# Pacing the per-chunk source-row gathers in the GpSimd program with a small fill and a self-wait

A Trainium2 kernel in raw Bass, reviewed for correctness before it was run.

## The reference

~~~python
import numpy as np
import jax
import jax.numpy as jnp
def _softmax(x, axis=-1):
    return jax.nn.softmax(x, axis=axis)
def _gelu(x):
    return jax.nn.gelu(x, approximate=True)
def _silu(x):
    return jax.nn.silu(x)
def _sigmoid(x):
    return jax.nn.sigmoid(x)
def _layernorm(x, axis=-1, eps=1e-05):
    m = jnp.mean(x, axis=axis, keepdims=True)
    v = jnp.var(x, axis=axis, keepdims=True)
    return (x - m) / jnp.sqrt(v + eps)
def _scatter_add(tgt, idx, src, axis=0):
    return tgt.at[idx].add(src)
def _segment_sum(src, seg, n):
    return jax.ops.segment_sum(src, seg, n)
kernel_name = 'mk_gps_d1_gnn_r8_133619'
def setup_inputs(seed: int=0):
    np.random.seed(seed)
    _w = jnp.asarray
    def _rec_inputs():
        import jax
        import jax.numpy as jnp
        _gk = jax.random.key(seed)
        x = -0.0002117 + 1 * jax.random.normal(jax.random.fold_in(_gk, 1), (12500, 256), jnp.float32)
        _s = jax.random.randint(jax.random.fold_in(_gk, 2), (100000,), 0, 12500, jnp.int32)
        _d = jax.random.randint(jax.random.fold_in(_gk, 3), (100000,), 0, 12500, jnp.int32)
        _loop = jnp.arange(12500, dtype=jnp.int32)
        src = jnp.concatenate([_s, _d, _loop])
        dst = jnp.concatenate([_d, _s, _loop])
        _o = jnp.argsort(dst, stable=True)
        src = src[_o]
        dst = dst[_o]
        edge_weight = jax.random.uniform(jax.random.fold_in(_gk, 12), (212500,), jnp.float32, 0.0, 0.03125)
        return (x, src, dst, edge_weight)
    x, src, dst, edge_weight = _rec_inputs()
    def _L0_gnn_setup():
        import jax, jax.numpy as jnp
        import numpy as np
        N_NODES = 12500
        N_EDGES = 400000
        DIM = 256
        LEAKY_SLOPE = 0.2
        EPS = 1e-12
        key = jax.random.key(seed)
        ks = jax.random.split(key, 8)
        embeddings = jax.random.normal(ks[0], (N_NODES, DIM), dtype=jnp.float32)
        edge_src = jax.random.randint(ks[1], (N_EDGES,), 0, N_NODES, dtype=jnp.int32)
        edge_dst = jax.random.randint(ks[2], (N_EDGES,), 0, N_NODES, dtype=jnp.int32)
        edge_val = jax.random.uniform(ks[3], (N_EDGES,), dtype=jnp.float32) / 32.0
        scale = 1.0 / np.sqrt(DIM)
        W1 = jax.random.normal(ks[4], (DIM, DIM), dtype=jnp.float32) * scale
        b1 = jax.random.normal(ks[5], (DIM,), dtype=jnp.float32) * 0.01
        W2 = jax.random.normal(ks[6], (DIM, DIM), dtype=jnp.float32) * scale
        b2 = jax.random.normal(ks[7], (DIM,), dtype=jnp.float32) * 0.01
        return {'embeddings': embeddings, 'edge_src': edge_src, 'edge_dst': edge_dst, 'edge_val': edge_val, 'W1': W1, 'b1': b1, 'W2': W2, 'b2': b2}
    _L0_gnn_all = _L0_gnn_setup()
    _L0_gnn_in = {k: v for k, v in _L0_gnn_all.items() if k in ('W1', 'b1', 'W2', 'b2')}
    del _L0_gnn_all
    def _L0_mix_setup():
        import jax, jax.numpy as jnp
        import numpy as np
        MIDC = 256
        HEADS = 8
        HEADC = MIDC // HEADS
        EPS = 1e-05
        def _ln(x, gamma, beta):
            mu = jnp.mean(x, axis=-1, keepdims=True)
            var = jnp.var(x, axis=-1, keepdims=True)
            return (x - mu) * jax.lax.rsqrt(var + EPS) * gamma + beta
        key = jax.random.key(seed)
        ks = jax.random.split(key, 8)
        B, HW, C = (8, 512, MIDC)
        s = 1.0 / np.sqrt(C)
        return {'x': jax.random.normal(ks[0], (B, HW, C), jnp.float32), 'w_qkv': jax.random.normal(ks[1], (C, 3 * C), jnp.float32) * s, 'b_qkv': jnp.zeros((3 * C,), jnp.float32), 'kln_g': jnp.ones((HEADC,), jnp.float32), 'kln_b': jnp.zeros((HEADC,), jnp.float32), 'vln_g': jnp.ones((HEADC,), jnp.float32), 'vln_b': jnp.zeros((HEADC,), jnp.float32), 'w1': jax.random.normal(ks[2], (C, C), jnp.float32) * s, 'b1': jnp.zeros((C,), jnp.float32), 'w2': jax.random.normal(ks[3], (C, C), jnp.float32) * s, 'b2': jnp.zeros((C,), jnp.float32)}
    _L0_mix_all = _L0_mix_setup()
    _L0_mix_in = {k: v for k, v in _L0_mix_all.items() if k in ('w_qkv', 'b_qkv', 'kln_g', 'kln_b', 'vln_g', 'vln_b', 'w1', 'b1', 'w2', 'b2')}
    del _L0_mix_all
    def _L0_ffn_setup():
        import math
        import jax, jax.numpy as jnp
        import numpy as np
        CAPACITY_FACTOR = 1.25
        key = jax.random.key(seed)
        ks = jax.random.split(key, 5)
        B, L, D, F, E = (8, 1024, 256, 1024, 8)
        h = jax.random.normal(ks[0], (B, L, D), dtype=jnp.float32)
        gate_w = jax.random.normal(ks[1], (D, E), dtype=jnp.float32) * 0.02
        gate_b = jnp.zeros((E,), dtype=jnp.float32)
        w1 = jax.random.normal(ks[2], (E, D, F), dtype=jnp.float32) * (1.0 / math.sqrt(D))
        b1 = jnp.zeros((E, F), dtype=jnp.float32)
        w2 = jax.random.normal(ks[3], (E, F, D), dtype=jnp.float32) * (1.0 / math.sqrt(F))
        b2 = jnp.zeros((E, D), dtype=jnp.float32)
        return {'h': h, 'gate_w': gate_w, 'gate_b': gate_b, 'w1': w1, 'b1': b1, 'w2': w2, 'b2': b2}
    _L0_ffn_all = _L0_ffn_setup()
    _L0_ffn_in = {k: v for k, v in _L0_ffn_all.items() if k in ('gate_w', 'gate_b', 'w1', 'b1', 'w2', 'b2')}
    del _L0_ffn_all
    return {'x': x, 'src': src, 'dst': dst, 'edge_weight': edge_weight, 'L0_gnn_W1': _L0_gnn_in['W1'], 'L0_gnn_b1': _L0_gnn_in['b1'], 'L0_gnn_W2': _L0_gnn_in['W2'], 'L0_gnn_b2': _L0_gnn_in['b2'], 'L0_mix_w_qkv': _L0_mix_in['w_qkv'], 'L0_mix_b_qkv': _L0_mix_in['b_qkv'], 'L0_mix_kln_g': _L0_mix_in['kln_g'], 'L0_mix_kln_b': _L0_mix_in['kln_b'], 'L0_mix_vln_g': _L0_mix_in['vln_g'], 'L0_mix_vln_b': _L0_mix_in['vln_b'], 'L0_mix_w1': _L0_mix_in['w1'], 'L0_mix_b1': _L0_mix_in['b1'], 'L0_mix_w2': _L0_mix_in['w2'], 'L0_mix_b2': _L0_mix_in['b2'], 'L0_ffn_gate_w': _L0_ffn_in['gate_w'], 'L0_ffn_gate_b': _L0_ffn_in['gate_b'], 'L0_ffn_w1': _L0_ffn_in['w1'], 'L0_ffn_b1': _L0_ffn_in['b1'], 'L0_ffn_w2': _L0_ffn_in['w2'], 'L0_ffn_b2': _L0_ffn_in['b2']}
def reference(x, src, dst, edge_weight, L0_gnn_W1, L0_gnn_b1, L0_gnn_W2, L0_gnn_b2, L0_mix_w_qkv, L0_mix_b_qkv, L0_mix_kln_g, L0_mix_kln_b, L0_mix_vln_g, L0_mix_vln_b, L0_mix_w1, L0_mix_b1, L0_mix_w2, L0_mix_b2, L0_ffn_gate_w, L0_ffn_gate_b, L0_ffn_w1, L0_ffn_b1, L0_ffn_w2, L0_ffn_b2):
    import jax
    import jax.numpy as jnp
    def _L0_gnn_ref(embeddings, edge_src, edge_dst, edge_val, W1, b1, W2, b2):
        import jax, jax.numpy as jnp
        import numpy as np
        N_NODES = 12500
        N_EDGES = 400000
        DIM = 256
        LEAKY_SLOPE = 0.2
        EPS = 1e-12
        ego_emb = embeddings @ W1.T + b1
        messages = edge_val[:, None] * embeddings[edge_src]
        neighbor_emb = jax.ops.segment_sum(messages, edge_dst, num_segments=embeddings.shape[0])
        interaction_emb = neighbor_emb * embeddings
        side_emb = (neighbor_emb + interaction_emb) @ W2.T + b2
        out = ego_emb + side_emb
        out = jnp.where(out >= 0, out, LEAKY_SLOPE * out)
        norm = jnp.sqrt(jnp.sum(out * out, axis=1, keepdims=True))
        return out / jnp.maximum(norm, EPS)
    def _L0_mix_ref(x, w_qkv, b_qkv, kln_g, kln_b, vln_g, vln_b, w1, b1, w2, b2):
        import jax, jax.numpy as jnp
        import numpy as np
        MIDC = 256
        HEADS = 8
        HEADC = MIDC // HEADS
        EPS = 1e-05
        def _ln(x, gamma, beta):
            mu = jnp.mean(x, axis=-1, keepdims=True)
            var = jnp.var(x, axis=-1, keepdims=True)
            return (x - mu) * jax.lax.rsqrt(var + EPS) * gamma + beta
        B, HW, C = x.shape
        bias = x
        qkv = (x @ w_qkv + b_qkv).reshape(B, HW, HEADS, 3 * HEADC)
        qkv = qkv.transpose(0, 2, 1, 3)
        q, k, v = jnp.split(qkv, 3, axis=-1)
        k = _ln(k, kln_g, kln_b)
        v = _ln(v, vln_g, vln_b)
        kv = jnp.einsum('bhnd,bhne->bhde', k, v) / HW
        out = jnp.einsum('bhnd,bhde->bhne', q, kv)
        out = out.transpose(0, 2, 1, 3).reshape(B, HW, C)
        ret = out + bias
        h = jax.nn.gelu(ret @ w1 + b1, approximate=False)
        return h @ w2 + b2 + bias
    def _L0_ffn_ref(h, gate_w, gate_b, w1, b1, w2, b2):
        import math
        import jax, jax.numpy as jnp
        import numpy as np
        CAPACITY_FACTOR = 1.25
        B, L, D = h.shape
        E = gate_w.shape[1]
        T = B * L
        C = max(1, math.ceil(CAPACITY_FACTOR * T / E))
        x = h.reshape(T, D)
        logits = x @ gate_w + gate_b
        probs = jax.nn.softmax(logits, axis=-1)
        idx = jnp.argmax(probs, axis=-1)
        prb = jnp.take_along_axis(probs, idx[:, None], axis=1)[:, 0]
        one_hot = jax.nn.one_hot(idx, E, dtype=jnp.float32)
        pos = (jnp.cumsum(one_hot, axis=0) * one_hot).sum(-1).astype(jnp.int32) - 1
        kept = pos < C
        pos_safe = jnp.where(kept, pos, C)
        buf = jnp.zeros((E, C, D), dtype=h.dtype).at[idx, pos_safe].set(x, mode='drop')
        hmid = jax.nn.relu(jnp.einsum('ecd,edf->ecf', buf, w1) + b1[:, None, :])
        ybuf = jnp.einsum('ecf,efd->ecd', hmid, w2) + b2[:, None, :]
        pos_g = jnp.minimum(pos, C - 1)
        y_tok = ybuf[idx, pos_g] * (prb * kept)[:, None]
        y = y_tok.reshape(B, L, D)
        y = jnp.nan_to_num(y, nan=0.0, posinf=10000.0, neginf=-10000.0)
        return y
    xn = _layernorm(x, axis=-1)
    x = x + _L0_gnn_ref(xn, src, dst, edge_weight, L0_gnn_W1, L0_gnn_b1, L0_gnn_W2, L0_gnn_b2) + _L0_mix_ref(xn[None], L0_mix_w_qkv, L0_mix_b_qkv, L0_mix_kln_g, L0_mix_kln_b, L0_mix_vln_g, L0_mix_vln_b, L0_mix_w1, L0_mix_b1, L0_mix_w2, L0_mix_b2)[0]
    x = x + _L0_ffn_ref(_layernorm(x, axis=-1)[None], L0_ffn_gate_w, L0_ffn_gate_b, L0_ffn_w1, L0_ffn_b1, L0_ffn_w2, L0_ffn_b2)[0]
    return x
_drawn_inputs = setup_inputs
def setup_inputs(seed=0):
    import zlib
    import numpy as np
    out = dict(_drawn_inputs(seed))
    spreads = {'L0_mix_b_qkv': (0.0, 0.1),
     'L0_mix_kln_g': (1.0, 0.6),
     'L0_mix_kln_b': (0.0, 0.39),
     'L0_mix_vln_g': (1.0, 0.547),
     'L0_mix_vln_b': (0.0, 0.36),
     'L0_mix_b1': (0.0, 0.1),
     'L0_mix_b2': (0.0, 0.1),
     'L0_ffn_gate_b': (0.0, 0.1),
     'L0_ffn_b1': (0.0, 0.8),
     'L0_ffn_b2': (0.0, 0.8)}
    factors = {'edge_weight': 8.0, 'L0_gnn_b1': 8.0, 'L0_gnn_W2': 8.0, 'L0_gnn_b2': 8.0}
    for name, (base, spread) in spreads.items():
        noise = np.random.default_rng([zlib.crc32(name.encode()), seed]).standard_normal(out[name].shape)
        drawn = base * np.exp(spread * noise) if base else spread * noise
        out[name] = jnp.asarray(drawn.astype(out[name].dtype))
    for name, factor in factors.items():
        out[name] = (out[name] * factor).astype(out[name].dtype)
    return out
~~~

## The kernel before

This version passed the check below.

Parts that the change does not touch are left out, as marked.

~~~python
import math
from contextlib import ExitStack
import concourse.bass as bass
from concourse import mybir
F32 = mybir.dt.float32
F32R = mybir.dt.float32r
I32 = mybir.dt.int32
ALU = mybir.AluOpType
ACT = mybir.ActivationFunctionType
AX = mybir.AxisListType
P = 128
GROUP = 4
WIN = 48
HALF = 64
MARGIN = 96
STEP = 16
WIDE = 500
EPS = 1e-5
NORM_EPS = 1e-12
LEAKY = 0.2
HEADC = 32
CAPACITY_FACTOR = 1.25
def build(nc, x, src, dst, weight, dst_grouped, gnn_w1t, gnn_b1, gnn_w2t, gnn_b2,
          wqt_bq, wkv, bkv, kv_gamma, kv_beta, mix_w1, mix_b1, mix_w2, mix_b2,
          gate_w, gate_b, ffn_w1, ffn_b1, ffn_w2, ffn_b2, out, edges):
    N, D = x.shape
    H = D // P
    T = -(-N // P)
    CHUNKS = src.shape[1]
    GROUPS = CHUNKS // GROUP
    PAIRS = GROUPS // 2
    NE = gate_w.shape[1]
    FF = ffn_w1.shape[2]
    FC = FF // P
    CAP = max(1, math.ceil(CAPACITY_FACTOR * N / NE))
    SLOT_TILES = -(-CAP // P)
    TABLE = NE * SLOT_TILES
    WIDE_WINDOWS = -(-N // WIDE)
    GE = 4
    EXPERT_W = H * FF + FC * D
    HID_W = FC * GE * P
    RT = 4
    RB = 7
    ACC_W = max(WIDE_WINDOWS * WIDE, T * P, N + WIN)
    HEADS = D // HEADC
    GP, GJ = dst_grouped.shape[0], dst_grouped.shape[1] // (GROUP * P)
# ... lines 47 to 51 left out
    with ctx:
        def sb(name, shape, dt=F32):
            return ctx.enter_context(nc.sbuf_tensor(name, shape, dt))
        def sem(name):
            return ctx.enter_context(nc.semaphore(name))
        def sems(name, n):
            return [sem(f"{name}{i}") for i in range(n)]
        xn_d = nc.dram_tensor("xn_scratch", [N, D], F32).ap()
        xnt_d = nc.dram_tensor("xnt_scratch", [H, P, T * P], F32).ap()
        h2_d = nc.dram_tensor("h2_scratch", [N, D], F32).ap()
        gmin_d = nc.dram_tensor("group_min_scratch", [GROUPS], I32).ap()
        acc = before_e.enter_context(nc.sbuf_tensor("acc", [P, H, ACC_W], F32, side="right"))
# ... lines 64 to 68 left out
        STEPS = -(-GROUPS // STEP)
# ... lines 70 to 74 left out
        eps_sb = sb("eps_sb", [P, 1])
        flag_f, flag_i = sb("flag_f", [P, 1]), sb("flag_i", [1, 1], I32)
        ROW_SLOTS = 6 * GROUP
        rows_sb = sb("rows_sb", [P, ROW_SLOTS, D])
        S_SLOTS, S_GROUPS = 3, 2
        s_sb = sb("s_sb", [P, S_SLOTS, S_GROUPS * GROUP, WIN])
        SUM_SLOTS = 2
        sums = sb("sums", [HALF + WIN, SUM_SLOTS, D])
        BA = 7
# ... lines 84 to 111 left out
        CS = 2
# ... lines 113 to 116 left out
        ARENA = 10256
        arena = before_e.enter_context(nc.sbuf_tensor("arena", [P, ARENA], F32, side="right"))
        psum = [ctx.enter_context(nc.psum_tensor(f"bank{i}", [P, 512], F32)) for i in range(8)]
# ... lines 120 to 131 left out
        A_SLOTS = 4
# ... lines 133 to 151 left out
        XS, RS, OS = 4, 3, 4
# ... lines 153 to 170 left out
        WIDE_SLOTS = 2
# ... lines 172 to 175 left out
        def sb_e(name, shape):
            return ctx.enter_context(nc.sbuf_tensor(name, shape, F32, side="right"))
# ... lines 178 to 181 left out
        RELU_SLOTS = 3
        relu = sb_e("relu", [P, RELU_SLOTS, GE * P])
        YS = 3
# ... lines 185 to 188 left out
        RX = 3 * GE
# ... lines 190 to 235 left out
        NB = len(batches)
        ACT_TILES = 4
# ... lines 238 to 261 left out
        KV_TICKS, KV_PAIRS, C_STEPS = T + 5, 56, 9
        side = [[] for _ in range(PAIRS + 1)]
        for k in range(KV_TICKS):
            side[min(k * KV_PAIRS // KV_TICKS, PAIRS)].append(("kv", k))
        for i in range(3):
            side[min(KV_PAIRS + i, PAIRS)].append(("fold", i))
        at = KV_PAIRS + 3
        ends = list(range(RB, T - 3, RB)) + [T - 3, T]
        routes = [range(a, b) for a, b in zip([0] + ends, ends) if a < b]
        assert T > 3 and all(len(v) <= RB for v in routes)
        def route_ticks(k):
            for b, tiles in enumerate(routes):
                since = k - (tiles[-1] + C_STEPS - 1)
                if 0 <= since < 3:
                    yield ("hot", "sums", "place")[since], b
            for t in range(T):
                if build_at[t] + 1 == k:
                    yield "table", t
            for t in range(T):
                if build_at[t] == k:
                    yield "build", t
        build_at = []
        for tiles in routes:
            for t in tiles:
                placed = tiles[-1] + C_STEPS - 1 + 3
                build_at.append(max([placed] + [at_ for at_ in build_at[-1:]] + [at_ + 1 for at_ in build_at[-2:-1]]))
        for k in range(build_at[-1] + 2):
            ready = groups_before(min(max(k - 2, 0), T - 1)) // 2 + 2
            at = max(at, ready, KV_PAIRS + 3 + k * 5 // 4)
            if k >= T + C_STEPS - 1:
                at = PAIRS
            side[min(at, PAIRS)].append(("c", k))
            side[min(at, PAIRS)].extend(route_ticks(k))
        def first_of(t):
            return max(v[0] for v in routes if v[0] <= t)
        def of_tick(k, order):
            return [(k - s, s) for s in order if 0 <= k - s < T]
        U_E = -(-SLOT_TILES // GE)
        assert U_E >= 2
        units = [(x_, j) for x_ in range(NE) for j in range(U_E)]
        K = len(units)
        def sizes_of(k):
            j = units[k][1]
            return [min(P, CAP - a * P) for a in range(j * GE, min(j * GE + GE, SLOT_TILES))]
        first_tile, first_pair = [0], [0]
        for k in range(K):
            first_tile.append(first_tile[-1] + len(sizes_of(k)))
            first_pair.append(first_pair[-1] + -(-len(sizes_of(k)) // 2))
        def xg_of(k):
            return xg_hl[:, k % 2, :].rearrange("p (k h n) -> p k h n", k=2, h=H)
        def w1_w2(w):
            return (w[:, 0:H * FF].rearrange("p (h f) -> p h f", h=H),
                    w[:, H * FF:EXPERT_W].rearrange("p (c d) -> p c d", c=FC))
        def splits(x_):
            return 1 if x_ == 0 else U_E - 1
        def w_split_value(x_):
            return sum(splits(i) for i in range(x_ + 1))
        def pair_cuts(pair):
            return [(P, 0, len(pair))] if pair[-1] == P else [(r, i, i + 1) for i, r in enumerate(pair)]
        pairs_e = []
        for k in range(K):
            for i0 in range(0, len(sizes_of(k)), 2):
                pairs_e.append((k, i0, sizes_of(k)[i0:i0 + 2]))
        def y_st_value(q):
            return 16 * sum(len(pairs_e[i][2]) for i in range(q % YS, q + 1, YS))
        def y_cut_value(q):
            return sum(len(pair_cuts(pairs_e[i][2])) for i in range(q + 1))
        def y_tile_value(q):
            return sum(len(pairs_e[i][2]) for i in range(q + 1))
        def sync_program(sp):
            sp.dma_start(acc[0:GP, 0, 0:GJ * GROUP * P].bitcast(I32), dst_grouped).then_inc(ld_gmin, 16)
            def load_a(b):
                if b >= A_SLOTS:
                    sp.wait_ge(xn_st[b % A_SLOTS], a_dma_value(b - A_SLOTS))
                for to, frm in batch_dmas(batches[b], x, xa[:, b % A_SLOTS]):
                    sp.dma_start(to, frm).then_inc(x_ld[b % A_SLOTS], 16)
            for b in range(min(3, NB)):
                load_a(b)
            sp.dma_start(rel_sb[:, :].bitcast(I32), dst).then_inc(ld_edges, 16)
            sp.dma_start(wgt_sb[:, :], weight).then_inc(ld_edges, 16)
            sp.dma_start(src_sb[:, :], src).then_inc(ld_edges, 16)
            sp.wait_ge(gmin_made, 1)
            sp.dma_start(gmin_d.rearrange("(p j) -> p j", j=GJ), gmin_cols[0:GP, :]).then_inc(ld_gmin, 16)
            sp.wait_ge(ld_gmin, 32)
            sp.dma_start(gmin_sb[:, :], gmin_d.rearrange("(a g) -> a g", a=1).broadcast_to([P, GROUPS])
                         ).then_inc(ld_gbc, 16)
            for b in range(3, NB):
                load_a(b)
            for b in range(max(0, NB - A_SLOTS), NB):
                sp.wait_ge(xn_st[b % A_SLOTS], a_dma_value(b))
            for to, frm in ((wkv_sb[:, :, :], halves(wkv)), (bkv_sb, row(bkv).broadcast_to([2, 2 * D])),
                            (gam_sb, everywhere(kv_gamma, 2 * D)), (bet_sb, everywhere(kv_beta, 2 * D))):
                sp.dma_start(to, frm).then_inc(wld, 16)
            for to, frm in ((w1m_sb, halves(mix_w1)), (wqt_sb, halves(wqt_bq)), (w2m_sb[:, :, :], halves(mix_w2)),
                            (w1g_sb[:, :, :], halves(gnn_w1t)), (w2g_sb[:, :, :], halves(gnn_w2t)),
                            (bias_raw[:, 0, :], row(mix_b2).broadcast_to([2, D])),
                            (bias_raw[:, 1, :], row(gnn_b1).broadcast_to([2, D])),
                            (bias_raw[:, 2, :], row(gnn_b2).broadcast_to([2, D])),
                            (b1m_sb[:, :], mix_b1), (gate_sb[:, :, :], halves(gate_w)),
                            (gateb_sb[:, :], everywhere(gate_b, NE))):
                sp.dma_start(to, frm).then_inc(wld2, 16)
            def load_turned(t):
                r, o = rows(t), t % XS
                if t == 0:
                    sp.wait_ge(folded, H)
                    for k in range(max(0, T - R1), T):
                        sp.wait_ge(xnt_st[k % R1], 16 * (k // R1 + 1))
                if t >= XS:
                    sp.wait_ge(c_mm, t - XS + 1)
                sp.dma_start(c_xnt[:, o, :, 0:r], xnt_d[:, :, t * P:t * P + r].rearrange("h p n -> p h n")
                             ).then_inc(c_ld[o], 16)
            def load_rows(t):
                r, o = rows(t), t % RS
                if t >= RS:
                    sp.wait_ge(c_based, t - RS + 1)
                sp.dma_start(c_rows[0:r, o, 0, :], x[t * P:t * P + r, :]).then_inc(cr_ld[o], 16)
                sp.dma_start(c_rows[0:r, o, 1, :], xn_d[t * P:t * P + r, :]).then_inc(cr_ld[o], 16)
            for p in range(PAIRS + 1):
                for kind, k in side[p]:
                    if kind == "kv":
                        for t, s in of_tick(k, (2, 0)):
                            r = rows(t)
                            if s == 0:
                                if t >= R1:
                                    sp.wait_ge(kv_turned, t - R1 + 1)
                                sp.dma_start(xb[0:r, t % R1, :], xn_d[t * P:t * P + r, :]).then_inc(xn_ld[t % R1], 16)
                            elif s == 2:
                                sp.wait_ge(kv_copied, t + 1)
                                sp.dma_start(xnt_d[:, :, t * P:t * P + r].rearrange("h p n -> p h n"),
                                             xnt[:, t % R1, :, 0:r]).then_inc(xnt_st[t % R1], 16)
                    elif kind == "c":
                        for t, s in of_tick(k, (2, 0)):
                            if s == 0:
                                load_turned(t)
                            elif s == 2:
                                load_rows(t)
            def load_expert(x_):
                if x_ >= 1:
                    sp.wait_ge(w_split, w_split_value(x_ - 1))
                if x_ >= 3:
                    sp.wait_ge(y_biased, y_cut_value(first_pair[U_E * (x_ - 2)] - 1))
                w1, w2 = w1_w2(w_raw)
                sp.dma_start(w1, ffn_w1[x_].rearrange("(h p) f -> p h f", p=P)).then_inc(w_ld[x_ % 2], 16)
                sp.dma_start(w2, ffn_w2[x_].rearrange("(c p) d -> p c d", p=P)).then_inc(w_ld[x_ % 2], 16)
                sp.dma_start(b2_slots[x_ % 3], ffn_b2[x_:x_ + 1, :].broadcast_to([P, D])).then_inc(w_ld[x_ % 2], 16)
            sp.wait_ge(c_mm, T)
            load_expert(0)
            sp.dma_start(fb1[:, :, :], ffn_b1).then_inc(b1_ld, 16)
            for x_ in range(1, NE):
                load_expert(x_)
            for t in range(max(0, T - OS), T):
                sp.wait_ge(c_st[t % OS], 32 * (t // OS + 1))
        def gpsimd_program(pool):
            pool.memset(eps_sb[:, :], EPS).then_inc(consts, 1)
            pool.memset(stat2[:, :, :], 1.0).then_inc(consts, 1)
            pool.iota(iota_win[:, :], [[1, WIN]], base=0, channel_multiplier=0,
                      allow_small_or_imprecise_dtypes=True).then_inc(consts, 1)
            pool.iota(iota_p[:, :], [[1, P]], base=0, channel_multiplier=0,
                      allow_small_or_imprecise_dtypes=True).then_inc(consts, 1)
            pool.memset(ident[:, :], 0.0).then_inc(consts, 1)
            pool.memset(ones[:, :], 1.0).then_inc(consts, 1)
            pool.wait_ge(consts, 6)
            pool.affine_select(out=ident[:, :], in_=ident[:, :], compare_op=ALU.not_equal, fill=1.0, base=0,
                               pattern=[[-1, P]], channel_multiplier=1).then_inc(consts, 1)
            pool.affine_select(out=upper[:, :], in_=ones[:, :], compare_op=ALU.is_ge, fill=0.0, base=0,
                               pattern=[[1, P]], channel_multiplier=-1).then_inc(consts, 1)
            pool.iota(starts[:, :].rearrange("p (a b) -> p a b", b=STEP), [[per_step, STEPS], [per_group, STEP]],
                      base=-MARGIN, channel_multiplier=0).then_inc(consts, 1)
            pool.iota(e_desc[:, :], [[-1, NE]], base=NE, channel_multiplier=0,
                      allow_small_or_imprecise_dtypes=True).then_inc(r_iota, 1)
            pool.iota(e_base[:, :], [[SLOT_TILES, NE]], base=0, channel_multiplier=0,
                      allow_small_or_imprecise_dtypes=True).then_inc(r_iota, 1)
            pool.iota(ids[:, :], [[P, T]], base=1, channel_multiplier=1,
                      allow_small_or_imprecise_dtypes=True).then_inc(r_iota, 1)
            pool.wait_ge(gmin_made, 1)
            pool.memset(acc[:, :, :], 0.0).then_inc(acc_zeroed, 1)
            for b in range(max(0, NB - A_SLOTS), NB):
                pool.wait_ge(xn_st[b % A_SLOTS], a_dma_value(b))
            pool.wait_ge(ld_edges, 48)
            pool.wait_ge(flag_done, 1)
            flag = pool.value_load(flag_i[:, :], min_val=0, max_val=1)
            with pool.If(flag):
                pool.iota(iota_wide, [[1, WIDE]], base=0, channel_multiplier=0,
                          allow_small_or_imprecise_dtypes=True).then_inc(far_pool, 1)
                pool.iota(far_steps[:, :], [[-WIDE, WIDE_WINDOWS]], base=0, channel_multiplier=0,
                          allow_small_or_imprecise_dtypes=True).then_inc(far_pool, 1)
                with nc.Fori(0, CHUNKS, engines=[mybir.EngineType.Pool]) as c:
                    pool.tensor_copy(far_idx[:, :], src_sb[:, bass.ds(c, 1)]).then_inc(far_done, 1)
                    pool.wait_ge(far_done, 1)
                    pool.sem_clear(far_done)
                    pool.indirect_dma_start(out=rows_sb[:, 0, :], out_offset=None, in_=xn_d,
                                            in_offset=bass.IndirectOffsetOnAxis(ap=far_idx[:, :], axis=0)
                                            ).then_inc(far_rows, 16)
                    pool.wait_ge(far_done, 1)
                    pool.sem_clear(far_done)
            for g in range(GROUPS):
                if g >= ROW_SLOTS // GROUP:
                    pool.wait_ge(pair_mm, (g - ROW_SLOTS // GROUP) // 2 + 1)
                for c in range(g * GROUP, (g + 1) * GROUP):
                    pool.indirect_dma_start(
                        out=rows_sb[:, c % ROW_SLOTS, :], out_offset=None, in_=xn_d,
                        in_offset=bass.IndirectOffsetOnAxis(ap=src_sb[:, c:c + 1], axis=0)
                    ).then_inc(row_ld[g % len(row_ld)], 16)
            halves_done = [0]
            def split_expert(x_, k, n):
                share = slice(k * EXPERT_W // n, (k + 1) * EXPERT_W // n)
                raw, w_hi, w_lo = (w[:, share] for w in (w_raw, *w_parts[x_ % 2]))
                pool.wait_ge(w_ld[x_ % 2], 48 * (x_ // 2 + 1))
                if x_ >= 2:
                    pool.wait_ge(l2_mm, first_pair[U_E * (x_ - 1)])
                pool.tensor_copy(w_hi.bitcast(F32R), raw).then_inc(w_hi_made, 1)
                halves_done[0] += 1
                pool.wait_ge(w_hi_made, halves_done[0])
                pool.tensor_tensor(w_lo.bitcast(F32R), raw, w_hi, ALU.subtract).then_inc(w_split, 1)
            split_expert(0, 0, 1)
            def gather_unit(k):
                x_, j = units[k]
                for i, r in enumerate(sizes_of(k)):
                    n = first_tile[k] + i
                    s, col = (k * GE + i) % RX, x_ * SLOT_TILES + j * GE + i
                    if k >= RX // GE:
                        pool.wait_ge(tr_turned, first_tile[k - RX // GE + 1])
                    pool.indirect_dma_start(
                        out=xs_slots[s][0:r, :], out_offset=None, in_=h2_d,
                        in_offset=bass.IndirectOffsetOnAxis(ap=gat_i[0:r, col:col + 1], axis=0)
                    ).then_inc(xs_ld[s], 16)
            def scatter_pair(q):
                k, i0, pair = pairs_e[q]
                x_, j = units[k]
                pool.wait_ge(y_done, y_cut_value(q))
                for i, r in enumerate(pair):
                    col = x_ * SLOT_TILES + j * GE + i0 + i
                    pool.indirect_dma_start(
                        out=out, out_offset=bass.IndirectOffsetOnAxis(ap=sca_i[0:r, col:col + 1], axis=0),
                        in_=yo[0:r, q % YS, i, :], in_offset=None, bounds_check=N - 1, oob_is_err=False,
                        compute_op=ALU.add).then_inc(y_st[q % YS], 16)
            pool.wait_ge(t_ready, 1)
            for t in range(max(0, T - OS), T):
                pool.wait_ge(c_st[t % OS], 32 * (t // OS + 1))
            for k in range(min(RX // GE, K)):
                gather_unit(k)
            pool.wait_ge(t_scatter, 1)
            for k in range(-1, K):
                if k >= 0:
                    for q in range(first_pair[k], first_pair[k + 1]):
                        scatter_pair(q)
                    if k + RX // GE < K:
                        gather_unit(k + RX // GE)
                if k + 1 < K:
                    x_, j = units[k + 1]
                    if x_ + 1 < NE and j < U_E - 1:
                        split_expert(x_ + 1, j, U_E - 1)
            for q in range(max(0, len(pairs_e) - YS), len(pairs_e)):
                pool.wait_ge(y_st[q % YS], y_st_value(q))
        def tensor_program(pe):
            pe.wait_ge(consts, 8)
            pe.wait_ge(flag_cols, 1)
            pe.matmul(psum[0][0:1, 0:P], flag_f[:, :], ident[:, :], start=True, stop=True).then_inc(flag_row, 1)
            def multiply_pair(p):
                pe.wait_ge(s_built, p + 1)
                for g in (2 * p, 2 * p + 1):
                    pe.wait_ge(row_ld[g % len(row_ld)], 16 * GROUP * (g // len(row_ld) + 1))
                if p >= 2:
                    pe.wait_ge(pair_copied, p - 1)
                for j in range(GROUP):
                    for i in range(2):
                        c = (2 * p + i) * GROUP + j
                        m = pe.matmul(psum[p % 2][i * HALF:i * HALF + WIN, 0:D], s_sb[:, p % S_SLOTS, i * GROUP + j, :],
                                      rows_sb[:, c % ROW_SLOTS, :], start=j == 0, stop=j == GROUP - 1)
                m.then_inc(pair_mm, 1)
            def turn_pair(p):
                pe.wait_ge(pair_copied, p + 1)
                if p:
                    pe.wait_ge(grp_added, 2 * p)
                for h in range(H):
                    m = pe.transpose(psum[7][:, h * P:h * P + HALF + WIN], sums[:, p % SUM_SLOTS, h * P:(h + 1) * P],
                                     ident[0:HALF + WIN, 0:HALF + WIN])
                m.then_inc(pair_turned, 1)
            def kv_step(t, s):
                r, par = rows(t), t % 2
                if s == 1:
                    pe.wait_ge(xn_ld[t % R1], 16 * (t // R1 + 1))
                    if t >= 1:
                        pe.wait_ge(kv_copied, t)
                    for h in range(H):
                        m = pe.transpose(psum[4][:, h * P:h * P + r], xb[0:r, t % R1, h * P:(h + 1) * P], ident[0:r, 0:r])
                    m.then_inc(kv_turned, 1)
                elif s == 2:
                    kv = psum[2 + par]
                    pe.wait_ge(centred, 1)
                    pe.wait_ge(kv_copied, t + 1)
                    if t >= 2:
                        pe.wait_ge(kv_scaled, t - 1)
                    pe.matmul(kv[0:r, :], ones_r[:, 0:r].bitcast(F32R), bkv_hl[:, :].bitcast(F32R), start=True, stop=False)
                    for h in range(H):
                        m = pe.matmul(kv[0:r, :], xnt[:, t % R1, h, 0:r], wkv_sb[:, h, :], start=False, stop=h == H - 1)
                    m.then_inc(kv_mm, 1)
                elif s == 5:
                    pe.wait_ge(kv_normed, t + 1)
                    for h in range(H):
                        m = pe.matmul(psum[5 + h][:, 0:P], kvn[0:r, par, h * P:(h + 1) * P],
                                      kvn[0:r, par, D + h * P:D + (h + 1) * P], start=t == 0, stop=t == T - 1)
                    m.then_inc(kv_outer, 1)
            def fold_step(i):
                if i == 1:
                    pe.wait_ge(fold_kv, 1)
                    pe.wait_ge(wld2, 16 * 11)
                    for h in range(H):
                        m = pe.matmul(psum[2 + h][:, 0:D + 1], kv_bd[:, h, :], wqt_sb[:, h, :], start=True, stop=True)
                    m.then_inc(fold_q, 1)
                elif i == 2:
                    pe.wait_ge(fold_p, 1)
                    for i in range(H):
                        for h in range(H):
                            pe.matmul(psum[4 + i][:, 0:D], pt_sb[:, h, i * P:(i + 1) * P], w1m_sb[:, h, :],
                                      start=h == 0, stop=h == H - 1)
                    for i in range(H):
                        for h in range(H):
                            m = pe.matmul(psum[2 + i][:, 0:1], w1m_sb[:, h, i * P:(i + 1) * P], pt_sb[:, h, D:D + 1],
                                          start=h == 0, stop=h == H - 1)
                    m.then_inc(fold_w, 1)
            def c_step(t, s):
                r, par = rows(t), t % 2
                if s == 1:
                    pe.wait_ge(c_ld[t % XS], 16 * (t // XS + 1))
                    if t == 0:
                        pe.wait_ge(folded, H)
                    if t >= 1:
                        pe.wait_ge(c_gelu, H * t)
                    if t >= 6:
                        pe.wait_ge(c_copied, t - 5)
                    for f in range(H):
                        for h in range(H):
                            m = pe.matmul(psum[2][:, f * P:f * P + r], weff[:, h, f * P:(f + 1) * P],
                                          c_xnt[:, t % XS, h, 0:r], start=h == 0, stop=h == H - 1)
                    m.then_inc(c_h_mm, 1)
                elif s == 3:
                    mix, gnn = psum[3 + par][0:r, 0:D], psum[3 + par][0:r, D:2 * D]
                    pe.wait_ge(c_gelu, H * (t + 1))
                    pe.wait_ge(c_summed, t + 1)
                    if t >= 2:
                        pe.wait_ge(c_leaky, t - 1)
                        pe.wait_ge(c_based, t - 1)
                    pe.matmul(mix, ones_r[:, 0:r].bitcast(F32R), bias_hl[:, 0, :].bitcast(F32R), start=True, stop=False)
                    for f in range(H):
                        pe.matmul(mix, c_hid[:, par, f, 0:r], w2m_sb[:, f, :], start=False, stop=f == H - 1)
                    pe.matmul(gnn, ones_r[:, 0:r].bitcast(F32R), bias_hl[:, 1, :].bitcast(F32R), start=True, stop=False)
                    for h in range(H):
                        pe.matmul(gnn, c_xnt[:, t % XS, h, 0:r], w1g_sb[:, h, :], start=False, stop=False)
                    for h in range(H):
                        m = pe.matmul(gnn, c_s[:, par, h, 0:r], w2g_sb[:, h, :], start=False, stop=h == H - 1)
                    m.then_inc(c_mm, 1)
                elif s == 7:
                    pe.wait_ge(c_h2, t + 1)
                    if t >= 1:
                        pe.wait_ge(c_copied, t)
                    pe.wait_ge(c_gelu, H * min(t + 6, T))
                    for h in range(H):
                        m = pe.transpose(psum[2][:, D + h * P:D + h * P + r], c_out[0:r, t % OS, 0, h * P:(h + 1) * P], ident[0:r, 0:r])
                    m.then_inc(c_turned, 1)
                elif s == 8:
                    pe.wait_ge(c_copied, t + 1)
                    if t >= 1:
                        pe.wait_ge(c_kept, t)
                    read = sum(v[-1] + 3 <= t for v in routes)
                    if read:
                        pe.wait_ge(r_read, read)
                    for h in range(H):
                        m = pe.matmul(psum[6][0:r, 0:NE], h2t[:, par, h, 0:r], gate_sb[:, h, :],
                                      start=h == 0, stop=h == H - 1)
                    m.then_inc(c_logit, 1)
            def side_step(kind, k):
                if kind == "kv":
                    for t, s in of_tick(k, (5, 2, 1)):
                        kv_step(t, s)
                elif kind == "fold":
                    fold_step(k)
                elif kind == "c":
                    for t, s in of_tick(k, (8, 7, 3, 1)):
                        c_step(t, s)
                elif kind == "sums":
                    b, n = k, len(routes[k]) * NE
                    pe.wait_ge(r_hot, b + 1)
                    pe.wait_ge(c_kept, min(routes[b][-1] + 2, T))
                    pe.matmul(psum[6][:, P:P + n], upper[:, :], flat2(hot)[:, 0:n], start=True, stop=False)
                    pe.matmul(psum[6][:, P:P + n], ones[:, :], flat2(before)[:, 0:n], start=False, stop=True
                              ).then_inc(r_sums, 1)
                elif kind == "table":
                    pe.wait_ge(t_built, 3 * (k + 1))
                    pe.matmul(psum[5][:, 0:2 * TABLE], at_row[:, k % RT, :], at_col[:, k % RT, :],
                              start=k == 0, stop=k == T - 1).then_inc(t_mm, 1)
            pe.wait_ge(flag_done, 1)
            flag = pe.value_load(flag_i[:, :], min_val=0, max_val=1)
            with pe.If(flag):
                with nc.Fori(0, CHUNKS, engines=[mybir.EngineType.PE]) as c:
                    pe.wait_ge(far_rows, (c + 1) * 16)
                    for u in range(WIDE_WINDOWS):
                        pe.wait_ge(far_s, u + 1)
                        if u == WIDE_WINDOWS - 1:
                            pe.sem_clear(far_s)
                        for h in range(H):
                            m = pe.matmul(psum[h][:, 0:WIDE], rows_sb[:, 0, h * P:(h + 1) * P],
                                          s_wide[:, u % WIDE_SLOTS, :], start=True, stop=True)
                        m.then_inc(far_sum, 1)
# ... lines 666 to 727 left out
        def vector_program(dve):
# ... lines 729 to 779 left out
            link(dve.tensor_single_scalar(far, far, 0.0, ALU.not_equal))
            dve.tensor_reduce(flag_f[:, :], far, AX.X, ALU.max).then_inc(flag_cols, 1)
            dve.wait_ge(flag_row, 1)
            link(dve.tensor_reduce(flag_f[0:1, :], psum[0][0:1, 0:P], AX.X, ALU.max))
            dve.tensor_copy(flag_i[:, :], flag_f[0:1, :]).then_inc(flag_done, 1)
            dve.wait_ge(wld, 64)
            for w, s in [(wkv_sb[:, h, :], wsum[:, h, :]) for h in range(H)] + [(bkv_sb, wsum[0:2, 0, :])]:
# ... lines 787 to 1092 left out
            PIECES = 5
# ... lines 1094 to 1267 left out
def kernel(**inputs):
# ... lines 1269 to 1288 left out
    def twice(name):
        return np.concatenate([np.tile(given[f"L0_mix_kln_{name}"], heads), np.tile(given[f"L0_mix_vln_{name}"], heads)])
# ... lines 1291 to 1313 left out
    for name, a in arrays.items():
        a = np.ascontiguousarray(a)
        feeds[f"{name}_in"] = a
        args.append(nc.dram_tensor(f"{name}_in", a.shape, my.dt.from_np(a.dtype), kind="ExternalInput").ap())
    args.append(nc.dram_tensor("out_dram", (n, d), my.dt.float32, kind="ExternalOutput").ap())
# ... lines 1319 to 1322 left out
~~~

## The change

The GpSimd program fetches the source rows of every edge chunk with an indirect DMA, four chunks to a group, into a ring of row slots. The change puts a one-column fill of `flag_f` after each gather. It counts the fill on `pool_seq` and has GpSimd wait for that count before it issues the next gather. Gathers are thus issued one at a time, with a completed Pool instruction between neighbours, and `flag_f` serves as the target because its value is no longer needed by then.

~~~diff
--- before.py
+++ after.py
@@ -461,8 +461,10 @@
                     pool.indirect_dma_start(
                         out=rows_sb[:, c % ROW_SLOTS, :], out_offset=None, in_=xn_d,
                         in_offset=bass.IndirectOffsetOnAxis(ap=src_sb[:, c:c + 1], axis=0)
                     ).then_inc(row_ld[g % len(row_ld)], 16)
+                    pool.memset(flag_f[:, :], 0.0).then_inc(pool_seq, 1)
+                    pool.wait_ge(pool_seq, c + 1)
             halves_done = [0]
             def split_expert(x_, k, n):
                 share = slice(k * EXPERT_W // n, (k + 1) * EXPERT_W // n)
                 raw, w_hi, w_lo = (w[:, share] for w in (w_raw, *w_parts[x_ % 2]))
~~~

## The check

The check is the build for the chip, then a run in the instruction-level simulator with its race detector on. The run must end, and the outputs must be finite and agree with the reference within bounds. The ways it can end:

A. it passes
B. a data race: two accesses to the same memory (SBUF, PSUM or DRAM) that nothing orders, a PSUM bank conflict among them
C. a semaphore race: a wait that different increments can meet, or an increment or clear that is not ordered with a wait and can change what the wait sees
D. deadlock or hang: instructions wait on each other for ever, whether the build finds the cycle, the simulator stops, or the run times out
E. NaN or inf turns up in an output or on the way
F. wrong values: finite, but they differ from the reference by more than the check allows
G. a read of memory that was never written or still holds another tile's data, or an access out of bounds
H. the build refuses the kernel: no space, an operand or instruction that the hardware rules do not allow, or a check of the builder such as low-precision accumulation
I. the chip stops the program with an error

## The review, before the run

**`flag_f`: writers, readers and order (the riskiest point).** A live tensor is now overwritten from another engine, so every earlier use has to be ordered before the first fill.
- VectorE writes all 128 rows with `dve.tensor_reduce(flag_f[:, :], far, AX.X, ALU.max).then_inc(flag_cols, 1)`.
- TensorE waits `flag_cols`, reads it in `pe.matmul(psum[0][0:1, 0:P], flag_f[:, :], ident[:, :], ...)` and increments `flag_row`.
- VectorE waits `flag_row`, rewrites row 0 inside `link(...)`, then reads it in `dve.tensor_copy(flag_i[:, :], flag_f[0:1, :]).then_inc(flag_done, 1)`.
- GpSimd executes `pool.wait_ge(flag_done, 1)` before the far-path branch, hence before the group loop.

The chain is transitive: reduce, matmul, second reduce, copy, `flag_done`, fill. Each earlier access has completed before the first memset. The branch value used later comes from `flag_i`, which the fill does not touch. `flag_f` is allocated with `sb` for the whole kernel, on the left side. The right-side space that is reused for the expert buffers therefore does not alias it. The only remaining hole would be another use of `flag_f` in an unseen part of the TensorE, VectorE or ScalarE programs, and its role as a flag makes that unlikely.

**Fill against fill.** Successive memsets write the same bytes. `pool.wait_ge(pool_seq, c + 1)` follows each one, so the next fill starts after the previous one has completed.

**`pool_seq` counts.** The two loops cover c = 0 … CHUNKS−1 once, in order. After the fill of chunk c there have been c+1 increments, and the wait asks for c+1. With 212,500 edges in 128-row chunks there are at least 1,661 chunks. GROUP of 4 and paired groups make that about 1,664, so the semaphore ends near 1,664. The `row_ld` semaphores take 64 per group and already reach counts of that order or more. The Python `c` rebinds the `Fori` register of the far path, so `c + 1` is a plain integer.

**Sharing of `pool_seq`.** The GpSimd and SP programs are visible in full and use it nowhere else. An increment from another engine would let a wait pass early. Its declaration lies in omitted lines, and the diff adds none. This is the place that deserves the least trust: a missing name would stop the build, and a shared one would make the wait ambiguous.

**Deadlock.** The new wait depends only on a Pool instruction issued just before it, with no input from another engine. The older wait `pool.wait_ge(pair_mm, (g - ROW_SLOTS // GROUP) // 2 + 1)` keeps its value and place. For g = 6 it asks for pair 0, whose eight gathers were issued long before. No cycle is added.

**Row slots.** There are 24 slots, and group g reuses the slots of group g−6. The pair containing group g−6 must be multiplied first, as before. The fill does not wait for the gather's data, and `row_ld` still tells TensorE when the rows have landed. Slower issue only delays consumers that already wait.

**Far path.** It sits before the loop. GpSimd leaves it, or skips it, before the first fill. Nothing in its GpSimd or TensorE code reads `flag_f`.

**Operand rules.** The fill is a `[128, 1]` fp32 SBUF write, a form GpSimd already uses for `eps_sb`. It touches no PSUM and reads nothing uninitialised.

**Later Pool work.** `split_expert` counts on `w_hi_made` and `w_split`. The gather and scatter phases use `xs_ld` and `y_st`. None of these counts shift.

**Numerics.** No value that reaches an output changes. The cost is about 1,664 small fills and self-waits, too little to make the run time out.

Chances: A 0.82, B 0.04, C 0.03, D 0.02, E 0.01, F 0.01, G 0.01, H 0.05, I 0.01.

Forecast: A

## The result

The version passed the check. It also gave the right result on a Trainium2 chip.

## An earlier try

An earlier version of this change failed with a data race:

~~~text
RaceCondition: Single-core race (core 0)
WRITE(pace) without proper synchronization with prior op WRITE(pace) which is Pool instruction #20, but this WRITE is only synchronized with Pool instructions through #14.
Prior Instruction I-1084 :  PL Memset out=[dt.float32@pace_set:[[1, 128], [1, 1]]] mode=Const constant=0 
Current Instruction I-1088 :  PL Memset out=[dt.float32@pace_set:[[1, 128], [1, 1]]] mode=Const constant=0 
~~~

From that version to this one:

~~~diff
--- before.py
+++ after.py
@@ -69,19 +69,18 @@
         STEPS = -(-GROUPS // STEP)
         iota_win = sb("iota_win", [P, WIN])
         iota_p = sb("iota_p", [P, P])
         ident = sb("ident", [P, P])
         upper = sb("upper", [P, P])
         ones = sb("ones", [P, P])
         eps_sb = sb("eps_sb", [P, 1])
         flag_f, flag_i = sb("flag_f", [P, 1]), sb("flag_i", [1, 1], I32)
         ROW_SLOTS = 6 * GROUP
-        pace = sb("pace", [P, 1])
         rows_sb = sb("rows_sb", [P, ROW_SLOTS, D])
         S_SLOTS, S_GROUPS = 3, 2
         s_sb = sb("s_sb", [P, S_SLOTS, S_GROUPS * GROUP, WIN])
         SUM_SLOTS = 2
         sums = sb("sums", [HALF + WIN, SUM_SLOTS, D])
         BA = 7
         stat6 = sb("stat6", [P, 2 * BA, 6])
         stat2 = sb("stat2", [P, 2 * BA, 2])
         std = sb("std", [P, 2 * BA])
@@ -457,19 +456,20 @@
                     pool.sem_clear(far_done)
             for g in range(GROUPS):
                 if g >= ROW_SLOTS // GROUP:
                     pool.wait_ge(pair_mm, (g - ROW_SLOTS // GROUP) // 2 + 1)
                 for c in range(g * GROUP, (g + 1) * GROUP):
                     pool.indirect_dma_start(
                         out=rows_sb[:, c % ROW_SLOTS, :], out_offset=None, in_=xn_d,
                         in_offset=bass.IndirectOffsetOnAxis(ap=src_sb[:, c:c + 1], axis=0)
                     ).then_inc(row_ld[g % len(row_ld)], 16)
-                    pool.memset(pace[:, :], 0.0)
+                    pool.memset(flag_f[:, :], 0.0).then_inc(pool_seq, 1)
+                    pool.wait_ge(pool_seq, c + 1)
             halves_done = [0]
             def split_expert(x_, k, n):
                 share = slice(k * EXPERT_W // n, (k + 1) * EXPERT_W // n)
                 raw, w_hi, w_lo = (w[:, share] for w in (w_raw, *w_parts[x_ % 2]))
                 pool.wait_ge(w_ld[x_ % 2], 48 * (x_ // 2 + 1))
                 if x_ >= 2:
                     pool.wait_ge(l2_mm, first_pair[U_E * (x_ - 1)])
                 pool.tensor_copy(w_hi.bitcast(F32R), raw).then_inc(w_hi_made, 1)
                 halves_done[0] += 1
~~~

## Why

**Fill against fill is the place that decides.** Every fill writes the same 128 one-column words, about 1,664 times if the review's estimate of CHUNKS holds. The version that passed has `pool.memset(flag_f[:, :], 0.0).then_inc(pool_seq, 1)` and then `pool.wait_ge(pool_seq, c + 1)`. `c` runs over 0 … CHUNKS−1 once, in order, because the inner range starts at `g * GROUP`. When GpSimd reaches the wait of chunk c, exactly c+1 increments have been issued. As long as no other code increments `pool_seq`, the wait can therefore be met only when the fill just issued, and all earlier ones, have completed. The next fill starts behind it.

**The earlier try shows what happens without that pair.** It had a bare `pool.memset(pace[:, :], 0.0)` after each gather. The detector stopped at two writes of `pace`. The prior one was "Pool instruction #20", and the current one was "only synchronized with Pool instructions through #14". Both are Memsets on GpSimd with the same operand, so program order on one engine did not count as an order.

Nothing else in the loop supplied one. The gather's increment on `row_ld` reports the gather's data and says nothing of the fill that follows it. The wait on `pair_mm` rests on those gathers through TensorE, so it does not cover the fills either. It is also absent for the first six groups.

This agrees with what the Trainium skill's "GPSIMD Engine Reference" says: completion holds back whatever waits on the instruction's semaphore, not the next Pool instruction. That page's measured case is a read of partitions that a different core wrote. Here each core rewrites its own partitions with the same zero. The evidence does not settle whether the earlier try would have done harm on a chip.

**The new target, `flag_f`.** Moving the fill from a private tile to a live one needs an order against older uses. VectorE's first reduce increments `flag_cols`. TensorE waits for it, reads `flag_f` in the matmul and increments `flag_row`. VectorE waits for that, reduces into `flag_f[0:1, :]` inside `link(...)`, and copies with `dve.tensor_copy(flag_i[:, :], flag_f[0:1, :]).then_inc(flag_done, 1)`. GpSimd waits `pool.wait_ge(flag_done, 1)` before the branch and so before the first fill. The branches read `flag_i`, which the fill leaves alone. With the fill ahead of that wait, the printed lines would show no order of GpSimd's write against TensorE's read (not run).

**The count.** A wait for `g + 1` in place of `c + 1` would stay at one for the four fills of group 0. After the first fill it would pass on older increments, and from the third fill on a fill would again have no order behind the one just before it (not run).

**Deadlock and values.** The new wait needs only a Pool instruction just ahead of it in the same program. No printed line reads the zeros.

**Not settled.** The repair changed two things at once, the target and the semaphore. The detector's text points at the missing order. No run is shown of a private `pace` tile with the semaphore, nor of `flag_f` without it. The declaration of `pool_seq` lies in omitted lines; the passing build shows that the name exists, and the pass shows no conflicting use on the path that ran. Whether the far path ran, and what the pacing does to the running time, is not shown.

## On a chip

This version also gave the right result on a Trainium2 chip, so for these inputs the simulator's pass left no question of values open. The result shows no time, so the cost or gain of the pacing is open, and the earlier try without the semaphore has no chip run shown.

## The review in hindsight

The forecast was right. The step that decided it is "Fill against fill": it saw that successive fills overwrite one another and closed the matter with `pool.wait_ge(pool_seq, c + 1)`. The earlier try failed at exactly that place, with the same kind of fill and no increment or wait. The count of c+1 increments against a wait for c+1, over both loops, is the other half of the proof.

The trace of `flag_f` through `flag_cols`, `flag_row` and `flag_done` was also needed, since the fill now lands on a tile that other engines had used.

One thing was left thin. The review called "`flag_f`: writers, readers and order" the riskiest point and gave the overlap of fills only two sentences. It did not say that without the wait GpSimd's program order would not have ordered them, which is the reason the wait is there at all. Its doubt about the declaration of `pool_seq` was fair for omitted lines, and the build and the run closed it.

## What to carry to other kernels

When a dummy write is added inside a loop on GpSimd, treat two of its trips as two accesses to the same memory: the race detector refused successive memsets of one tile on one engine, with a gather between them, that nothing counted and waited for. Check that the wait's number equals the increments issued so far on every trip, and that a semaphore on a neighbouring DMA is not taken as covering the write. When a live tensor is borrowed as the target, follow every earlier reader and writer to a wait that stands before the first new write, and look for later code that still reads the old value.
